# A change to a kernel

A Trainium2 kernel in Tile for eight cores. Each change is traced through the code before it is run; then its result is given, and at the end why.

## The inputs

From the reference program:

~~~python
kernel_name = 'mk_conv_attn_hybrid_d2_conv_nchw256_7828d5'
~~~

The reference program's inputs, by name, type and shape, before any split over the cores:

~~~text
x: bfloat16 [8, 256, 32, 32]
L0_conv_w_qkv: bfloat16 [256, 1536]
L0_conv_b_qkv: bfloat16 [1536]
L0_conv_w_out: bfloat16 [512, 256]
L0_conv_b_out: bfloat16 [256]
L1_attn_W: bfloat16 [256, 256]
L1_ffn_router_w: bfloat16 [8, 256]
L1_ffn_w1: bfloat16 [8, 256, 256]
L1_ffn_b1: bfloat16 [8, 256]
L1_ffn_w2: bfloat16 [8, 256, 256]
L1_ffn_b2: bfloat16 [8, 256]
~~~

## The kernel

This version passes the check below. Parts that the changes do not touch are left out, as marked.

~~~python
import concourse.bass as bass
import concourse.tile as tile
from concourse import mybir
from concourse.libnrt import PhysicalAddress, get_dma_mask_from_physical, logical_to_physical_core_id
F32 = mybir.dt.float32
BF16 = mybir.dt.bfloat16
ACTF = mybir.ActivationFunctionType
ALU = mybir.AluOpType
AX = mybir.AxisListType
GROUPS = [list(range(8))]
def input_shard_spec():
    return {"x": (("core_a", "core_b", "hbm"), None, None, None)}
def make_ident(nc, t):
    nc.gpsimd.memset(t, 0.0)
    nc.gpsimd.affine_select(
        out=t, in_=t, compare_op=ALU.not_equal, fill=1.0, base=0,
        pattern=[[-1, 128]], channel_multiplier=1,
    )
def kernel(tc, ins, outs):
# ... lines 20 to 28 left out
    with tc.tile_pool(name="const", bufs=1) as cp, \
         tc.tile_pool(name="ps", bufs=1, space=bass.MemoryType.PSUM) as pp:
        def big(n, dt=F32):
            return pp.tile([128, 4096 // (4 if dt == F32 else 2)], dt, name=n, tag="big", bufs=3)
        def mm(n, dt=F32):
            return pp.tile([128, 2048 // (4 if dt == F32 else 2)], dt, name=n, tag="mm", bufs=2)
        xT = cp.tile([128, 2, 1024], BF16, name="xT")
        wq = cp.tile([128, 2, 1536], BF16, name="wq")
        bq_st = cp.tile([128, 2, 64], BF16, name="bq_st")
        wz = cp.tile([128, 512], BF16, name="wz")
# ... lines 39 to 50 left out
        ident = cp.tile([128, 128], BF16, name="ident")
        make_ident(nc, ident[:])
        bv = cp.tile([128, 8, 64], BF16, name="bv")
        nc.gpsimd.dma_start(out=bv[:], in_=b_qkv.rearrange("(h t d) -> h t d", h=8, t=3)[:, 2, :].partition_broadcast(128))
        bo = cp.tile([128, 256], BF16, name="bo")
        nc.gpsimd.dma_start(out=bo[:], in_=b_out[:].partition_broadcast(128))
        wo = cp.tile([128, 8, 256], BF16, name="wo")
# ... lines 58 to 60 left out
        Wt = cp.tile([128, 2, 256], BF16, name="Wt")
        nc.sync.dma_start(out=Wt[:], in_=W.rearrange("(k p) d -> p k d", p=128))
        rb_st = cp.tile([128, 2, 256], BF16, name="rb_st")
# ... lines 64 to 66 left out
        b2t = cp.tile([128, 256], BF16, name="b2t")
        nc.gpsimd.memset(b2t[:], 0.0)
        nc.sync.dma_start(out=b2t[0:8, :], in_=b2[:])
        w1t = cp.tile([128, 8, 2, 256], BF16, name="w1t")
        w2t = cp.tile([128, 8, 2, 256], BF16, name="w2t")
        for e0 in range(0, 8, 2):
            nc.sync.dma_start(out=w1t[:, e0:e0 + 2], in_=w1[e0:e0 + 2].rearrange("e (k p) f -> p e k f", p=128))
            nc.sync.dma_start(out=w2t[:, e0:e0 + 2], in_=w2[e0:e0 + 2].rearrange("e (k p) f -> p e k f", p=128))
        neghalf = cp.tile([128, 8], F32, name="neghalf")
        nc.gpsimd.memset(neghalf[:], -0.5)
        rev = cp.tile([128, 4, 8], F32, name="rev")
        for e in range(8):
            nc.gpsimd.memset(rev[:, :, e:e + 1], float(8 - e))
        bqT = cp.tile([128, 24], F32, name="bqT")
        bq8 = cp.tile([128, 1], F32, name="bq8")
        rbT = cp.tile([128, 2, 2, 8], BF16, name="rbT")
        b1T = cp.tile([128, 2, 8], F32, name="b1T")
        ones = cp.tile([128, 128], F32, name="ones")
        nc.gpsimd.memset(ones[:], 1.0)
        half = cp.tile([128, 1], F32, name="half")
        nc.gpsimd.memset(half[:], 0.5)
        ibo = cp.tile([128, 128], BF16, name="ibo")
        nc.gpsimd.memset(ibo[:], 1.0 / 128)
# ... lines 90 to 100 stand in the diff
        k_sb = cp.tile([128, 8, 1024], BF16, name="k_sb")
        v_sb = cp.tile([128, 8, 512], BF16, name="v_sb")
        resT = cp.tile([128, 8, 512], BF16, name="resT")
        Z = cp.tile([128, 9, 8], F32, name="Z")
        shift = cp.tile([128, 1], F32, name="shift")
        sched = tc.manual_schedule(engines={PE, ACT, DVE, POOL})
        sched.__enter__()
        def proj_q(h, on_act=False):
            ps = mm("psq")
            for kc in range(2):
                for hf in range(2):
                    nc.tensor.matmul(ps[hf * 64:hf * 64 + 64, :], lhsT=wq5[:, kc, h, 0, :],
                                     rhs=xT[:, kc, hf * 512:hf * 512 + 512], start=kc == 0, stop=kc == 1)
            if on_act:
                nc.scalar.activation(out=q_sb[:, h, :], in_=ps[:], func=ACTF.Identity, bias=bq8[:], scale=0.125)
            else:
                nc.vector.tensor_scalar(out=q_sb[:, h, :], in0=ps[:], scalar1=bqT[:, 3 * h:3 * h + 1], scalar2=0.125, op0=ALU.add, op1=ALU.mult)
        def proj_k(h, hf):
            ps = mm("psk")
            for kc in range(2):
                for dup in range(2):
                    nc.tensor.matmul(ps[dup * 64:dup * 64 + 64, :], lhsT=wq5[:, kc, h, 1, :],
                                     rhs=xT[:, kc, hf * 512:hf * 512 + 512], start=kc == 0, stop=kc == 1)
            nc.vector.tensor_scalar(out=k_sb[:, h, hf * 512:hf * 512 + 512], in0=ps[:], scalar1=bqT[:, 3 * h + 1:3 * h + 2], scalar2=None, op0=ALU.add)
        def proj_v(jt):
            ps = mm("psv")
            for kc in range(2):
                nc.tensor.matmul(ps[:], lhsT=xT[:, kc, jt * 128:jt * 128 + 128], rhs=wq5[:, kc, :, 2, :], start=kc == 0, stop=kc == 1)
            nc.vector.tensor_tensor(out=v_sb[:, jt, :], in0=ps[:], in1=bv[:].rearrange("p h d -> p (h d)"), op=ALU.add)
        osum = {}
        def obank(c):
            t = osum[c // 2]
            o = (c % 2) * 256
            return (t[:, o:o + 256], t[:, 512 + o:512 + o + 256])
        def opre_a(p):
            t = osum[p] = big("osum")
            for hf in range(2):
                nc.tensor.matmul(t[:, hf * 512:hf * 512 + 512], lhsT=ibo[:], rhs=bo[:].unsqueeze(1).to_broadcast([128, 2, 256]), start=True, stop=False, skip_group_check=True)
        def opre_b(p):
            for c in (2 * p, 2 * p + 1):
                for hf in range(2):
                    nt = hf * 4 + c
                    for kc in range(2):
                        nc.tensor.matmul(obank(c)[hf][:, kc * 128:kc * 128 + 128], lhsT=xT[:, kc, nt * 128:nt * 128 + 128], rhs=ident[:], start=False, stop=False, skip_group_check=True)
        def oheads(p, hs):
            for c in (2 * p, 2 * p + 1):
                for h in hs:
                    for hf in range(2):
                        nc.tensor.matmul(obank(c)[hf], lhsT=resT[hf * 64:hf * 64 + 64, h, c * 128:c * 128 + 128], rhs=wo[hf * 64:hf * 64 + 64, h, :],
                                         start=False, stop=h == H - 1, skip_group_check=True)
        with tc.tile_pool(name="P", bufs=2) as Pp, tc.tile_pool(name="sm", bufs=2) as sp:
            wps = mm("warm")
            for i in range(10):
                nc.tensor.matmul(wps[:], lhsT=wz[:, 0:128], rhs=wz[:], start=True, stop=True)
            tp = mm("tp", BF16)
            nc.tensor.transpose(tp[:, 0:128], bq_st[:].rearrange("p a d -> p (a d)"), ident[:])
            nc.vector.tensor_copy(bqT[:], tp[:, 0:24])
            nc.vector.tensor_scalar(out=bq8[:], in0=bqT[:, 0:1], scalar1=0.125, scalar2=None, op0=ALU.mult)
            Ps, pvs, sct = {}, {}, {}
            zjunk = sp.tile([128, 512], BF16, name="zjunk", bufs=1)
            by_dve = lambda h, jt: 1 <= h <= 6 and jt in (1, 2, 3, 4)
            def qk(s):
# ... lines 163 to 165 left out
                ps = sct[s] = big("pss")
                for hf in range(2):
                    nc.tensor.matmul(ps[:, hf * 512:hf * 512 + 512], lhsT=k_sb[hf * 64:hf * 64 + 64, h, jt * 128:jt * 128 + 128],
                                     rhs=q_sb[hf * 64:hf * 64 + 64, h, :], start=True, stop=True)
# ... lines 170 to 173 left out
            def zsum(s):
                h, jt = divmod(s, 8)
                if by_dve(h, jt):
                    nc.vector.tensor_tensor_reduce(out=zjunk[:], in0=Ps[h][:, jt, 0:512], in1=Ps[h][:, jt, 512:1024], scale=1.0, scalar=0.0,
                                                   op0=ALU.add, op1=ALU.add, accum_out=Z[:, h, jt:jt + 1])
            def pv_scale(h):
                rz = sp.tile([128, 8], F32, name="rz")
                nc.vector.reciprocal(rz[:], Z[:, h, :])
                vs = sp.tile([128, 8, 64], BF16, name="vs")
                nc.vector.tensor_tensor(out=vs[:], in0=v_sb[:, :, h * 64:h * 64 + 64], in1=rz[:].unsqueeze(2).to_broadcast([128, 8, 64]), op=ALU.mult)
                pvs[h] = [vs, None]
            def pv_mm(h, jt, src=None):
                vs = pvs[h][0]
                if jt == 0:
                    pvs[h][1] = mm("pspv")
                acc = pvs[h][1]
                P = src if src is not None else Ps[h]
                for hf in range(2):
                    nc.tensor.matmul(acc[hf * 64:hf * 64 + 64, :], lhsT=vs[:, jt, :], rhs=P[:, jt, hf * 512:hf * 512 + 512],
# ... lines 193 to 197 left out
            def pv_few(h, j0, j1):
                if j0 == 0:
                    pvs[h] = [sp.tile([128, 8, 64], BF16, name="vs"), None]
                vs, n = pvs[h][0], j1 - j0
                rz = sp.tile([128, 8], F32, name="rz")
                nc.vector.reciprocal(rz[:, 0:n], Z[:, h, j0:j1])
                nc.vector.tensor_tensor(out=vs[:, j0:j1], in0=v_sb[:, j0:j1, h * 64:h * 64 + 64], in1=rz[:, 0:n].unsqueeze(2).to_broadcast([128, n, 64]), op=ALU.mult)
# ... lines 205 to 207 left out
            def l1_shift(step):
                if step == 0:
                    sq = sp.tile([128, 512], F32, name="sq", bufs=1)
# ... lines 211 to 213 left out
                if step == 1:
                    ssq = shf["ssq"] = sp.tile([128, 1], F32, name="ssq")
                    nc.vector.tensor_reduce(out=ssq[:], in_=shf["sq"][:], axis=AX.X, op=ALU.add)
                if step == 2:
                    ps = mm("pssq")
                    nc.tensor.matmul(ps[:, 0:1], lhsT=ones[:], rhs=shf["ssq"][:], start=True, stop=True)
                    tot = sp.tile([128, 1], F32, name="tot")
                    nc.vector.tensor_copy(tot[:], ps[:, 0:1])
                    root = sp.tile([128, 1], F32, name="root")
                    nc.gpsimd.tensor_tensor(out=root[:], in0=tot[:], in1=half[:], op=ALU.pow)
                    nc.gpsimd.tensor_scalar(out=shift[:], in0=root[:], scalar1=-3.2, scalar2=0.0, op0=ALU.mult, op1=ALU.add)
            def stage_small():
                tp = mm("tps", BF16)
                for i in range(2):
                    for k in range(2):
                        j = i * 2 + k
                        nc.tensor.transpose(tp[:, j * 128:j * 128 + 128], rb_st[:, i, k * 128:k * 128 + 128], ident[:])
                tpv = tp[:, 0:512].rearrange("p (i k e) -> p i k e", i=2, k=2)
# ... lines 232 to 299 left out
                        pv_few(7, 6, 7)
                        pv_few(7, 7, 8)
                        pv_out(7, parts=2)
                        opre_a(1)
                        oheads(0, [7])
                        opre_b(1)
                        oheads(1, range(8))
        lp = tc.alloc_tile_pool(name="late", bufs=1, reuse_waits="tile")
        t1 = lp.tile([128, 8, 256], F32, name="t1")
        t2 = t1
        xn = lp.tile([128, 8, 258], BF16, name="xn")
# ... lines 311 to 317 stand in the diff
        rs1 = lp.tile([128, 8], F32, name="rs1")
        nm1 = lp.tile([128, 8], F32, name="nm1")
        st2 = lp.tile([128, 8, 2], F32, name="st2")
        rs2 = lp.tile([128, 8], F32, name="rs2")
        nm2 = lp.tile([128, 8], F32, name="nm2")
        RZ = lp.tile([128, 8], F32, name="RZ")
# ... lines 324 to 332 stand in the diff
                ve = sp.tile([128, 2], F32, name="ve")
                nc.vector.tensor_scalar(out=ve[:], in0=st[:, sl, 1], scalar1=eps, scalar2=None, op0=ALU.add)
                nc.gpsimd.tensor_tensor(out=rs[:, sl], in0=ve[:], in1=neghalf[:, 0:2], op=ALU.pow)
            def negmean(st, rs, nm, sl):
                nc.vector.scalar_tensor_tensor(out=nm[:, sl], in0=st[:, sl, 0], scalar=-1.0, in1=rs[:, sl], op0=ALU.mult, op1=ALU.mult)
            def norm_a(dst, src, nm, rs, nt):
                nc.scalar.activation(out=dst, in_=src, func=ACTF.Identity, bias=nm[:, nt:nt + 1], scale=rs[:, nt:nt + 1])
            def norm_v(dst, src, st, rs, nt):
                nc.vector.tensor_scalar(out=dst, in0=src, scalar1=st[:, nt, 0:1], scalar2=rs[:, nt:nt + 1], op0=ALU.subtract, op1=ALU.mult)
            def pos(nt):
                return (nt % 4) * 2 + nt // 4
            def nat(j):
                return (j % 2) * 4 + j // 2
            def stats2(srcs, st, nts):
                b6 = [sp.tile([128, 6], F32, name="b6") for _ in srcs]
                for t, src in zip(b6, srcs):
                    nc.vector.bn_stats(t[:], src)
                for t, nt in zip(b6, nts):
                    nc.vector.bn_aggr(st[:, nt, :], t[:])
            def mid(fast):
                cs = lambda c: slice(c, 8, 4)
                tps, zps = {}, {}
                zps[0] = big("zpa")
                def warm(t, n):
# ... lines 357 to 367 stand in the diff
                    for hf in range(2):
                        for k in range(2):
                            nc.tensor.transpose(tps[c][:, (k * 2 + hf) * 128:(k * 2 + hf) * 128 + 128], xn[:, hf * 4 + c, k * 128:k * 128 + 128], ident[:])
                def xevac(c):
                    nc.vector.tensor_copy(xnT[:, :, c * 256:c * 256 + 256], tps[c][:, 0:512].rearrange("p (k n) -> p k n", k=2))
                def zproj(c):
                    zp = zps[c // 2][:, (c % 2) * 512:(c % 2) * 512 + 512]
                    for d in range(2):
                        for k in range(2):
                            nc.tensor.matmul(zp[:, d * 256:d * 256 + 256], lhsT=Wt[:, k, d * 128:d * 128 + 128], rhs=xnT[:, k, c * 256:c * 256 + 256], start=k == 0 and d == 0, stop=k == 1 and d == 1, skip_group_check=True)
                def zevac(c, act):
                    zp = zps[c // 2][:, (c % 2) * 512:(c % 2) * 512 + 512]
                    o, i = zT[:, :, c * 256:c * 256 + 256], zp.rearrange("p (d n) -> p d n", d=2)
                    if act:
# ... lines 382 to 427 stand in the diff
                for i in range(2):
                    j = 2 * mp + i
                    for k in range(2):
                        nc.tensor.matmul(S[:, i * 512:i * 512 + 512], lhsT=zT[:, k, j * 128:j * 128 + 128], rhs=xnT[:, k, h * 512:h * 512 + 512], start=k == 0, stop=k == 1)
            def s_exp(mp, h):
                nc.scalar.activation(out=PT[:, 2 * mp:2 * mp + 2, h * 512:h * 512 + 512], in_=ss[mp, h][:].rearrange("p (i n) -> p i n", i=2), func=ACTF.Exp, bias=shift[:])
# ... lines 434 to 458 stand in the diff
                if fast:
                    s_all(1, 1)
                y_mm(0, [3])
                if fast:
                    s_all(2, 1)
                    s_all(3, 1)
            def y_out(n0):
                for nt in (n0, n0 + 1):
                    nc.vector.reciprocal(RZ[:, nt:nt + 1], ys[nt][:, 256:257])
                    nc.vector.scalar_tensor_tensor(out=t2[:, nt, :], in0=ys[nt][:, 0:256], scalar=RZ[:, nt:nt + 1], in1=t1[:, nt, :], op0=ALU.mult, op1=ALU.add)
            def y_stats(n0):
                nts = (n0, n0 + 1)
# ... lines 471 to 484 stand in the diff
                        nc.tensor.transpose(tp[:, (k * 2 + i) * 128:(k * 2 + i) * 128 + 128], xbs[GT[g][i0 + i]][:, k * 128:k * 128 + 128], ident[:])
                o, s = xn2T[g][:, :, i0 * 128:i0 * 128 + 256], tp[:, 0:512].rearrange("p (k n) -> p k n", k=2)
                if act:
                    nc.scalar.copy(out=o, in_=s)
                else:
                    nc.vector.tensor_copy(o, s)
            B3 = [128, 4, 8]
            def bc(t):
                return t.unsqueeze(2).to_broadcast(B3)
            rt = {}
            def router_a(g):
                ps = big("psl")
                for i in range(4):
                    for k in range(2):
                        nc.tensor.matmul(ps[:, i * 8:i * 8 + 8], lhsT=xn2T[g][:, k, i * 128:i * 128 + 128], rhs=rbT[:, 0, k, :], start=(i == 0 and k == 0), stop=(i == 3 and k == 1), skip_group_check=True)
                psv = ps[:, 0:32].rearrange("p (t e) -> p t e", t=4)
                m4 = sp.tile([128, 4], F32, name="m4")
                d = sp.tile(B3, F32, name="d")
                nc.vector.tensor_reduce(out=m4[:], in_=psv, axis=AX.X, op=ALU.max)
                nc.vector.tensor_tensor(out=d[:], in0=psv, in1=bc(m4[:]), op=ALU.subtract)
                rt[g] = d
            def router_b(g):
                d = rt[g]
                th = sp.tile(B3, F32, name="th")
                nc.scalar.activation(out=th[:], in_=d[:], func=ACTF.Tanh, scale=0.5)
                key = sp.tile(B3, F32, name="key")
                nc.vector.scalar_tensor_tensor(out=key[:], in0=rev[:], scalar=2e-6, in1=d[:], op0=ALU.mult, op1=ALU.add)
                v8 = sp.tile(B3, F32, name="v8")
                for i in range(4):
                    nc.vector.max(out=v8[:, i, :], in_=key[:, i, :])
                den = sp.tile(B3, F32, name="den")
                nc.vector.tensor_scalar(out=den[:], in0=th[:], scalar1=-1.0, scalar2=1.0, op0=ALU.mult, op1=ALU.add)
                sel = sp.tile(B3, F32, name="sel")
                nc.vector.tensor_tensor(out=sel[:], in0=key[:], in1=v8[:, :, 1:2].to_broadcast(B3), op=ALU.is_ge)
                nc.vector.reciprocal(den[:], den[:])
                E = sp.tile(B3, F32, name="E")
                nc.vector.scalar_tensor_tensor(out=E[:], in0=th[:], scalar=1.0, in1=den[:], op0=ALU.add, op1=ALU.mult)
                s4 = sp.tile([128, 4], F32, name="s4")
                nc.vector.tensor_tensor(out=sel[:], in0=sel[:], in1=E[:], op=ALU.mult)
                nc.vector.tensor_reduce(out=s4[:], in_=E[:], axis=AX.X, op=ALU.add)
                dn = sp.tile([128, 4], F32, name="dn")
                nc.vector.tensor_reduce(out=dn[:], in_=sel[:], axis=AX.X, op=ALU.add)
                nc.vector.scalar_tensor_tensor(out=dn[:], in0=s4[:], scalar=1e-12, in1=dn[:], op0=ALU.mult, op1=ALU.max)
                nc.vector.reciprocal(dn[:], dn[:])
                nc.vector.tensor_tensor(out=cw[g][:, :, 0:8], in0=sel[:], in1=bc(dn[:]), op=ALU.mult)
            def router_c(g):
                tp = mm("tpc", BF16)
                for i in range(4):
                    nc.tensor.transpose(tp[:, i * 128:i * 128 + 128], cw[g][:, i, :], ident[:])
                nc.vector.tensor_copy(cT[g][:], tp[:, 0:512])
            def router_d(g):
# ... lines 536 to 544 stand in the diff
                    for k in range(2):
                        nc.tensor.matmul(hp[:, f * 512:f * 512 + 512], lhsT=w1t[:, e, k, f * 128:f * 128 + 128], rhs=xn2T[g][:, k, :], start=k == 0, stop=k == 1)
                for f in range(2):
                    nc.scalar.activation(out=gelu_t(g, e)[:, f, :], in_=hp[:, f * 512:f * 512 + 512], func=ACTF.Gelu, bias=b1T[:, f, e:e + 1])
# ... lines 549 to 565 stand in the diff
                    y_stats(n0)
                for n0 in (0, 4):
# ... lines 568 to 595 stand in the diff
                nc.vector.tensor_reduce(out=f4[:, 1:2], in_=zf, axis=AX.X, op=ALU.min)
                nc.vector.tensor_scalar(out=f4[:, 4:5], in0=f4[:, 0:1], scalar1=1e33, scalar2=None, op0=ALU.is_gt)
                nc.vector.scalar_tensor_tensor(out=f4[:, 5:6], in0=f4[:, 1:2], scalar=1e-26, in1=f4[:, 4:5], op0=ALU.is_lt, op1=ALU.max)
            def check_b():
                nc.vector.tensor_reduce(out=f4[:, 2:3], in_=RZ[:], axis=AX.X, op=ALU.max)
                nc.vector.tensor_reduce(out=f4[:, 3:4], in_=RZ[:], axis=AX.X, op=ALU.min)
                nc.vector.scalar_tensor_tensor(out=f4[:, 6:7], in0=f4[:, 2:3], scalar=1e26, in1=f4[:, 5:6], op0=ALU.is_gt, op1=ALU.max)
                nc.vector.scalar_tensor_tensor(out=f4[:, 7:8], in0=f4[:, 3:4], scalar=1e-33, in1=f4[:, 6:7], op0=ALU.is_lt, op1=ALU.max)
            def check_c():
                ps = mm("psf")
                nc.tensor.matmul(ps[0:1, 0:1], lhsT=f4[:, 7:8], rhs=ones[:, 0:1], start=True, stop=True)
                nc.vector.tensor_copy(flag[:], ps[0:1, 0:1])
            def l0_safe():
                for h in range(H):
                    nmx = sp.tile([128, 8], F32, name="nmx")
                    for jt in range(8):
                        S = big("S0")
                        for hf in range(2):
                            nc.tensor.matmul(S[:, hf * 512:hf * 512 + 512], lhsT=k_sb[hf * 64:hf * 64 + 64, h, jt * 128:jt * 128 + 128],
                                             rhs=q_sb[hf * 64:hf * 64 + 64, h, :], start=True, stop=True)
                        nc.vector.tensor_reduce(out=nmx[:, jt:jt + 1], in_=S[:], axis=AX.X, op=ALU.max, negate=True)
# ... lines 617 to 623 stand in the diff
                        pv_mm(h, jt, PT)
                    pv_out(h)
            def l1_safe():
                for j in range(8):
                    S = big("S1")
                    for hf in range(2):
                        for k in range(2):
# ... lines 631 to 649 stand in the diff
                    opre_b(p)
                    oheads(p, range(8))
                mid(False)
# ... lines 653 to 683 stand in the diff
                        me = arm.pa.phys
                        if rank == 0:
                            total = 0
                            for r in range(1, 8):
                                src = logical_to_physical_core_id(base + r, arm.node_id_4, trn_type="TRN2")
                                total += bin(get_dma_mask_from_physical(src, me)).count("1")
                            tcc.wait_entry_barrier(synchronizes=[every[i][:]])
                            tcc.wait_inc(tcc.sems[i], total, acquire=[every[i][:]])
                        else:
                            dst = logical_to_physical_core_id(base, arm.node_id_4, trn_type="TRN2")
                            pa = PhysicalAddress.from_phys(dst, node_id=arm.node_id_4)
                            tcc.remote_dma(
                                every[i][:, rank - 1], ob[i][:],
# ... lines 697 to 735 stand in the diff
~~~

## The check

Each version is built for the chip and then run in the instruction-level simulator with its race detector on. The run must end, and the outputs must be finite and agree with the reference within bounds. A version can fail by a data race, a semaphore race, a deadlock, NaN or inf, wrong values, a read of memory that it has not written, or a refusal by the build. The simulator fills memory that was never written with NaN and refuses most reads of bytes that still belong to an earlier tile. Tile gives a tile its slot at its first write; tiles of one tag take their slots in the order in which the code first writes them, while other ready work may be reordered; a deadlock over slots is found when the kernel is built.

## Change 1, to the kernel above

~~~diff
--- before.py
+++ after.py
@@ -90,11 +90,11 @@
         cw = [cp.tile([128, 4, 128], BF16, name=f"cw{g}") for g in range(2)]
         for g in range(2):
             nc.gpsimd.memset(cw[g][:], 0.0)
-        PIECES = [(0, 256, (0, 1)), (512, 256, (0, 1)), (256, 256, (0, 1)), (768, 256, (0,)), (768, 256, (1,))]
+        PIECES = [(0, (0, 1), 0), (0, (0, 1), 1), (1, (0, 1), 0), (1, (0,), 1), (1, (1,), 1)]
         GT = [(0, 1, 4, 5), (2, 3, 6, 7)]
         every = []
-        for i, (_, ln, ds) in enumerate(PIECES):
-            ev = cp.tile([128, 7, len(ds), ln], BF16, name=f"every{i}")
+        for i, (_, qs, _) in enumerate(PIECES):
+            ev = cp.tile([128, 7, len(qs), 256], BF16, name=f"every{i}")
             nc.gpsimd.memset(ev[:], 0.0)
             every.append(ev)
         q_sb = cp.tile([128, 8, 512], BF16, name="q_sb")
@@ -311,7 +311,7 @@
         nc.gpsimd.memset(xn[:, :, 256:258], 1.0)
         xnT = lp.tile([128, 2, 1024], BF16, name="xnT")
         zT = lp.tile([128, 2, 1024], BF16, name="zT")
-        PT = lp.tile([128, 8, 1024], BF16, name="PT", tag="PT")
+        PT = lp.tile([128, 8, 1024], BF16, name="PT")
         xn2T = [lp.tile([128, 2, 512], BF16, name=f"xn2T{g}") for g in range(2)]
         u = lp.tile([128, 8, 256], BF16, name="u")
         st1 = lp.tile([128, 8, 2], F32, name="st1")
@@ -324,9 +324,10 @@
         ge = [lp.tile([128, 2, 512], BF16, name=f"ge{e}") for e in range(8)]
         cbc = [lp.tile([128, 8, 512], BF16, name=f"cbc{g}") for g in range(2)]
         cT = [lp.tile([128, 512], BF16, name=f"cT{g}") for g in range(2)]
-        ob = [lp.tile([128, len(ds), ln], BF16, name=f"ob{i}") for i, (_, ln, ds) in enumerate(PIECES)]
+        ob = [lp.tile([128, len(qs), 256], BF16, name=f"ob{i}") for i, (_, qs, _) in enumerate(PIECES)]
+        ge1 = lp.tile([128, 8, 2, 512], BF16, name="ge1")
         flag = lp.tile([1, 1], mybir.dt.int32, name="flag")
-        with tc.tile_pool(name="wk", bufs=2) as wp, tc.tile_pool(name="sm1", bufs=4) as sp, \
+        with tc.tile_pool(name="sm1", bufs=3) as sp, \
              tc.tile_pool(name="dr", bufs=1, space=bass.MemoryType.DRAM) as dp:
             cd = [dp.tile([8, 512], BF16, name=f"cd{g}") for g in range(2)]
             def rstd(st, rs, sl, eps):
@@ -357,11 +358,14 @@
                     for i in range(n):
                         nc.tensor.matmul(t[:, 0:512], lhsT=wz[:, 0:128], rhs=wz[:], start=True, stop=True)
                 def st(c):
-                    stats2(obank(c), st1, (c, c + 4))
+                    stats2([t1[:, c, :], t1[:, c + 4, :]], st1, (c, c + 4))
                     rstd(st1, rs1, cs(c), 1e-5)
                 def xnorm(c):
-                    negmean(st1, rs1, nm1, cs(c))
-                    norm_a(xn[:, c, 0:256], t1[:, c, :], nm1, rs1, c)
+                    if c < 2:
+                        negmean(st1, rs1, nm1, cs(c))
+                        norm_a(xn[:, c, 0:256], t1[:, c, :], nm1, rs1, c)
+                    else:
+                        norm_v(xn[:, c, 0:256], t1[:, c, :], st1, rs1, c)
                     norm_v(xn[:, c + 4, 0:256], t1[:, c + 4, :], st1, rs1, c + 4)
                 def xtrans(c):
                     tps[c] = mm("tpa", BF16)
@@ -382,46 +386,47 @@
                         nc.scalar.copy(out=o, in_=i)
                     else:
                         nc.vector.tensor_copy(o, i)
-                def t1copy(p):
-                    for hf in range(2):
-                        n0 = hf * 4 + 2 * p
-                        nc.scalar.copy(out=t1[:, n0:n0 + 2, :], in_=osum[p][:, hf * 512:hf * 512 + 512].rearrange("p (a n) -> p a n", a=2))
-                warm(zps[0], 2)
+                def t1copy(c):
+                    nc.scalar.copy(out=t1[:, c:c + 5:4, :], in_=osum[c // 2][:].rearrange("p (h n) -> p h n", h=2)[:, :, (c % 2) * 256:(c % 2) * 256 + 256])
+                t1copy(0)
+                t1copy(1)
                 st(0)
                 st(1)
-                t1copy(0)
+                warm(zps[0], 2)
                 xnorm(0)
                 xtrans(0)
                 warm(zps[0], 1)
                 xnorm(1)
                 xevac(0)
                 xtrans(1)
+                t1copy(2)
                 st(2)
                 xevac(1)
                 zproj(0)
                 zevac(0, True)
                 zproj(1)
                 zevac(1, True)
+                t1copy(3)
                 st(3)
                 if fast:
-                    s_mm(0, 0)
-                    s_mm(1, 0)
-                t1copy(1)
-                if fast:
-                    s_exp(0, 0)
+                    s_all(0, 0)
+                    s_all(1, 0)
+                y_alloc_b(0)
                 xnorm(2)
                 xtrans(2)
+                if fast:
+                    y_mm(0, [0], (2, 4))
                 xevac(2)
-                if fast:
-                    s_exp(1, 0)
                 xnorm(3)
                 xtrans(3)
-                xevac(3)
                 zps[1] = big("zpb")
                 zproj(2)
                 zevac(2, False)
+                if fast:
+                    y_mm(0, [1], (2, 4))
+                xevac(3)
                 zproj(3)
-                zevac(3, True)
+                zevac(3, False)
             ys, ss = {}, {}
             def s_mm(mp, h):
                 S = ss[mp, h] = big("S")
@@ -434,25 +439,24 @@
             def s_all(mp, h):
                 s_mm(mp, h)
                 s_exp(mp, h)
-            def y_mm(h, mps):
+            def y_mm(h, mps, r=(0, 4)):
                 for mp in mps:
-                    for nt in GT[h]:
+                    for nt in GT[h][r[0]:r[1]]:
                         for j in (2 * mp, 2 * mp + 1):
                             nc.tensor.matmul(ys[nt], lhsT=PT[:, j, pos(nt) * 128:pos(nt) * 128 + 128], rhs=xn[:, nat(j), 0:257], start=j == 0, stop=j == 7)
-            def y_alloc(h):
+            def y_alloc_a(h):
                 for nt in GT[h][:2]:
                     ys[nt] = mm("psy")[:, 0:257]
+            def y_alloc_b(h):
                 t = big("psyb")
                 for i, nt in enumerate(GT[h][2:]):
                     ys[nt] = t[:, i * 512:i * 512 + 257]
             def l1_a(fast):
                 if fast:
                     s_all(2, 0)
-                y_alloc(0)
-                y_mm(0, [0])
-                if fast:
                     s_all(3, 0)
-                y_mm(0, [1])
+                y_alloc_a(0)
+                y_mm(0, [0, 1], (0, 2) if fast else (0, 4))
                 if fast:
                     s_all(0, 1)
                 y_mm(0, [2])
@@ -471,14 +475,14 @@
                 stats2([t2[:, nt, :] for nt in nts], st2, nts)
                 rstd(st2, rs2, slice(n0, n0 + 2), 1e-5)
             def resid(nt):
-                nc.gpsimd.tensor_tensor(out=u[:, nt, :], in0=t2[:, nt, :], in1=xbs[nt][:], op=ALU.add)
-            xbs = [lp.tile([128, 256], BF16, name=f"xb{nt}") for nt in range(8)]
+                nc.gpsimd.tensor_tensor(out=u[:, nt, :], in0=t2[:, nt, :], in1=xbs[nt], op=ALU.add)
+            xbs = [zT[:, nt // 4, (nt % 4) * 256:(nt % 4) * 256 + 256] for nt in range(8)]
             def norm2(nt, act):
                 xb = xbs[nt]
                 if act:
-                    norm_a(xb[:], t2[:, nt, :], nm2, rs2, nt)
+                    norm_a(xb, t2[:, nt, :], nm2, rs2, nt)
                 else:
-                    norm_v(xb[:], t2[:, nt, :], st2, rs2, nt)
+                    norm_v(xb, t2[:, nt, :], st2, rs2, nt)
             def trans2(g, i0, tp, act):
                 for i in range(2):
                     for k in range(2):
@@ -536,9 +540,9 @@
                 nc.sync.dma_start(out=cd[g][:], in_=cT[g][0:8, :])
                 for e in range(0, 8, 2):
                     nc.sync.dma_start(out=cbc[g][:, e:e + 2], in_=cd[g][e:e + 2, :].partition_broadcast(128))
-            ge1 = []
+            ya = {}
             def gelu_t(g, e):
-                return ge[e][:] if g == 0 else ge1[0][:, e]
+                return ge[e][:] if g == 0 else ge1[:, e]
             def up(g, e):
                 hp = big("hp")
                 for f in range(2):
@@ -549,17 +553,47 @@
             def scale(g, e):
                 t = gelu_t(g, e)
                 nc.vector.tensor_tensor(out=t, in0=t, in1=cbc[g][:, e, :].unsqueeze(1).to_broadcast([128, 2, 512]), op=ALU.mult)
-            def down(g, q, e, dst, first):
-                for d, ps in dst:
-                    for f in range(2):
-                        nc.tensor.matmul(ps, lhsT=w2t[:, e, f, d * 128:d * 128 + 128], rhs=gelu_t(g, e)[:, f, q * 256:q * 256 + 256],
-                                         start=(e == 0 and f == 0 and d == first), stop=False, skip_group_check=True)
-            def finish(g, q, dst):
-                for d, ps in dst:
-                    for i in range(2):
-                        nt = GT[g][q * 2 + i]
-                        nc.tensor.matmul(ps[:, i * 128:i * 128 + 128], lhsT=u[:, nt, d * 128:d * 128 + 128], rhs=ident[:], start=False, stop=False, skip_group_check=True)
-                    nc.tensor.matmul(ps, lhsT=b2t[:, d * 128:d * 128 + 128], rhs=cT[g][:, q * 256:q * 256 + 256], start=False, stop=True, skip_group_check=True)
+            def down(g, e, d, ps, cols, stop=False):
+                for f in range(2):
+                    nc.tensor.matmul(ps, lhsT=w2t[:, e, f, d * 128:d * 128 + 128], rhs=gelu_t(g, e)[:, f, cols],
+                                     start=False, stop=stop and f == 1, skip_group_check=True)
+            def base(g, d, ps, q0, n):
+                nc.tensor.matmul(ps, lhsT=b2t[:, d * 128:d * 128 + 128], rhs=cT[g][:, q0 * 256:q0 * 256 + n], start=True, stop=False, skip_group_check=True)
+                for i in range(n // 128):
+                    nc.tensor.matmul(ps[:, i * 128:i * 128 + 128], lhsT=u[:, GT[g][q0 * 2 + i], d * 128:d * 128 + 128], rhs=ident[:], start=False, stop=False, skip_group_check=True)
+            ALLC = slice(0, 512)
+            def moe_a():
+                for e in range(6, 8):
+                    up(0, e)
+                tpb = [mm("tpb", BF16) for _ in range(2)]
+                for nt in (2, 3, 6, 7):
+                    norm2(nt, False)
+                trans2(1, 0, tpb[0], False)
+                trans2(1, 2, tpb[1], False)
+                for nt in GT[0]:
+                    resid(nt)
+                for e in range(2):
+                    scale(0, e)
+                router_a(1)
+                router_b(1)
+                for e in range(2, 8):
+                    scale(0, e)
+                for nt in GT[1]:
+                    resid(nt)
+                ya[0] = mm("ya")
+                base(0, 0, ya[0][:], 0, 512)
+                for e in range(8):
+                    down(0, e, 0, ya[0][:], ALLC, e == 7)
+                    up(1, e)
+                    if e == 3:
+                        router_c(1)
+                        router_d(1)
+                for e in range(8):
+                    scale(1, e)
+                ya[1] = mm("ya")
+                base(0, 1, ya[1][:], 0, 512)
+                for e in range(8):
+                    down(0, e, 1, ya[1][:], ALLC, e == 7)
             def tail(main):
                 for n0 in (0, 4):
                     y_out(n0)
@@ -568,28 +602,30 @@
                     negmean(st2, rs2, nm2, slice(n0, n0 + 1))
                     norm2(n0, True)
                     norm2(n0 + 1, False)
-                y_alloc(1)
+                y_alloc_a(1)
+                y_alloc_b(1)
                 y_mm(1, range(3))
                 tpa, tpb = big("tpa", BF16), big("tpb", BF16)
                 trans2(0, 0, tpa, True)
                 trans2(0, 2, tpb, False)
                 y_mm(1, [3])
                 router_a(0)
+                y_out(6)
                 router_b(0)
+                up(0, 0)
+                up(0, 1)
+                router_c(0)
+                router_d(0)
                 y_out(2)
-                y_out(6)
-                up(0, 0)
                 if main:
                     check_b()
                     check_c()
-                up(0, 1)
-                router_c(0)
-                if main:
-                    rvs.append(nc.values_load(flag[0:1, 0:1], min_val=0, max_val=128))
+                y_stats(6)
                 y_stats(2)
-                y_stats(6)
-                for e in range(2, 6):
-                    up(0, e)
+                up(0, 2)
+                up(0, 3)
+                up(0, 4)
+                up(0, 5)
             def check_a():
                 zf = Z[:, 0:8].rearrange("p a b -> p (a b)")
                 nc.vector.tensor_reduce(out=f4[:, 0:1], in_=zf, axis=AX.X, op=ALU.max)
@@ -617,7 +653,7 @@
                         nc.scalar.activation(out=PT[:, jt, :], in_=S[:], func=ACTF.Exp, bias=nmx[:, jt:jt + 1], accum_out=Z[:, h, jt:jt + 1])
                     rz = sp.tile([128, 8], F32, name="rzs")
                     nc.vector.reciprocal(rz[:], Z[:, h, :])
-                    vs = wp.tile([128, 8, 64], BF16, name="vss", bufs=1)
+                    vs = u[:, 0:2, :].rearrange("p a (b d) -> p (a b) d", d=64)
                     nc.vector.tensor_tensor(out=vs[:], in0=v_sb[:, :, h * 64:h * 64 + 64], in1=rz[:].unsqueeze(2).to_broadcast([128, 8, 64]), op=ALU.mult)
                     pvs[h] = [vs, None]
                     for jt in range(8):
@@ -631,19 +667,20 @@
                             nc.tensor.matmul(S[:, hf * 512:hf * 512 + 512], lhsT=xnT[:, k, j * 128:j * 128 + 128], rhs=zT[:, k, hf * 512:hf * 512 + 512], start=k == 0, stop=k == 1)
                     nmx = sp.tile([128, 1], F32, name="nmx1")
                     nc.vector.tensor_reduce(out=nmx[:], in_=S[:], axis=AX.X, op=ALU.max, negate=True)
-                    Pn = wp.tile([128, 1024], BF16, name="Pn", bufs=1)
+                    Pn = u[:, 4:8, :].rearrange("p a n -> p (a n)")
                     nc.scalar.activation(out=Pn[:], in_=S[:], func=ACTF.Exp, bias=nmx[:])
                     tp = mm("tpp", BF16)
                     for m in range(8):
                         nc.tensor.transpose(tp[:, m * 128:m * 128 + 128], Pn[:, m * 128:m * 128 + 128], ident[:])
                     nc.vector.tensor_copy(PT[:, :, j * 128:j * 128 + 128], tp[:].rearrange("p (m n) -> p m n", m=8))
             f4 = lp.tile([128, 8], F32, name="f4")
-            rvs = []
             mid(True)
             check_a()
             l1_a(True)
             tail(True)
-            with tc.If(rvs[0] != 0, preferred_fallthrough_block=True):
+            moe_a()
+            rv = nc.values_load(flag[0:1, 0:1], min_val=0, max_val=128)
+            with tc.If(rv != 0, preferred_fallthrough_block=True):
                 l0_safe()
                 for p in range(2):
                     opre_a(p)
@@ -653,31 +690,12 @@
                 l1_safe()
                 l1_a(False)
                 tail(False)
-            router_d(0)
-            for nt in (2, 3, 6, 7):
-                norm2(nt, False)
-            for nt in GT[0]:
-                resid(nt)
-            up(0, 6)
-            tpb = mm("tpb", BF16)
-            trans2(1, 0, tpb, False)
-            up(0, 7)
-            tpb = mm("tpb", BF16)
-            trans2(1, 2, tpb, False)
-            router_a(1)
-            for e in range(2):
-                scale(0, e)
-            router_b(1)
-            for nt in GT[1]:
-                resid(nt)
-            for e in range(2, 8):
-                scale(0, e)
+                moe_a()
             sched.__exit__(None, None, None)
-            ge1.append(lp.tile([128, 8, 2, 512], BF16, name="ge1", tag="PT"))
             ov = out.rearrange("b (d p) h w -> p b d (h w)", p=128)
             with tc.collective(replica_groups=GROUPS, shared_outs=[ev[:] for ev in every], sems=len(PIECES)) as tcc:
                 def send(i):
-                    n0, ln, ds = PIECES[i]
+                    g, qs, d = PIECES[i]
                     for arm in tc.SwitchCoreId([mybir.EngineType.Pool]):
                         rank = arm.logical % 8
                         base = arm.logical - rank
@@ -697,39 +715,27 @@
                                 remote_sem=tcc.sems[i], pid=pa.pnc, routing_id=pa.rid,
                                 dma_engine_mask=get_dma_mask_from_physical(me, dst),
                             )
-                    for j, d in enumerate(ds):
-                        eng = nc.sync if d == 0 else nc.scalar
-                        eng.dma_start(out=ov[:, 0, d, n0:n0 + ln], in_=ob[i][:, j, :])
-                        eng.dma_start(out=ov[:, 1:8, d, n0:n0 + ln], in_=every[i][:, :, j, :])
+                    for j, q in enumerate(qs):
+                        n0 = g * 256 + q * 512
+                        eng = nc.sync if j == 0 else nc.scalar
+                        eng.dma_start(out=ov[:, 0, d, n0:n0 + 256], in_=ob[i][:, j, :])
+                        eng.dma_start(out=ov[:, 1:8, d, n0:n0 + 256], in_=every[i][:, :, j, :])
                 with tc.manual_schedule(engines={PE, ACT, DVE}):
-                    def piece(i, dsts, g, q):
-                        finish(g, q, dsts)
-                        for j, (d, ps) in enumerate(dsts):
-                            nc.scalar.copy(out=ob[i][:, j, :], in_=ps)
+                    def piece(i, ps):
+                        nc.scalar.copy(out=ob[i][:].rearrange("p q n -> p (q n)"), in_=ps)
                         send(i)
-                    def both(t):
-                        return [(0, t[:, 0:256]), (1, t[:, 256:512])]
-                    ya = both(mm("ya"))
+                    piece(0, ya[0][:])
+                    piece(1, ya[1][:])
+                    yc = mm("yc")
+                    base(1, 0, yc[:], 0, 512)
+                    yd = big("yd")
+                    for q in range(2):
+                        base(1, 1, yd[:, q * 512:q * 512 + 256], q, 256)
                     for e in range(8):
-                        down(0, 0, e, ya, 0)
-                        up(1, e)
-                        if e == 3:
-                            router_c(1)
-                            router_d(1)
-                    piece(0, ya, 0, 0)
-                    for e in range(8):
-                        scale(1, e)
-                    ya = both(mm("ya"))
-                    for e in range(8):
-                        down(0, 1, e, ya, 0)
-                    piece(1, ya, 0, 1)
-                    ya = both(mm("ya"))
-                    for e in range(8):
-                        down(1, 0, e, ya, 0)
-                    piece(2, ya, 1, 0)
-                    for d in range(2):
-                        ya = [(d, mm("yc")[:, 0:256])]
+                        down(1, e, 0, yc[:], ALLC, e == 7)
+                    piece(2, yc[:])
+                    for q in range(2):
                         for e in range(8):
-                            down(1, 1, e, ya, d)
-                        piece(3 + d, ya, 1, 1)
+                            down(1, e, 1, yd[:, q * 512:q * 512 + 256], slice(q * 256, q * 256 + 256), e == 7)
+                        piece(3 + q, yd[:, q * 512:q * 512 + 256])
         lp.release()
~~~

### Trace

1. The diff, hunk by hunk.
 - `PIECES` becomes (g, qs, d); the `every` tiles have the same sizes in a new layout.
 - `PT` loses its tag. `ge1` becomes a tile of its own (16384 B). `wk` goes, and `sm1` drops from 4 to 3 bufs.
 - `mid`: `t1copy` per c, stats from `t1`, `s_mm` and `s_exp` joined into `s_all`, partial `y_mm` moved in, `y_alloc_b(0)` early.
 - `y_alloc` splits into `y_alloc_a` (two `mm` tiles) and `y_alloc_b` (one `big`). `l1_a` is reordered.
 - `xbs` become views of `zT`.
 - `down`/`finish` become `down`/`base`, and `moe_a` is new with `ya` (tag `mm`).
 - `tail` is reordered around `y_out`, `router_c` and the checks.
 - `vss` and `Pn` become views of `u`.
 - `moe_a` runs before the If and inside it; `ya` is read after the If. The send loop and pieces are rewritten.

2. `PIECES`. Piece 0 = (0,(0,1),0) is g=0, d=0, both halves, so n0 = 0 and 512. Piece 2 has g=1, so n0 = 256 and 768. Pieces 3 and 4 have one q each. `n0 = g * 256 + q * 512` agrees with GT[1] = (2,3,6,7): q=0 is tiles 2,3 (columns 256..511), q=1 is tiles 6,7 (768..1023). All 1024 columns of both d are covered once. Closed.

3. `t1copy(c)`. `t1[:, c:c+5:4, :]` gives c and c+4; for c=3, 3:8:4 gives 3 and 7. The source takes `(c % 2) * 256` from each 512 half, the same halves that `obank(c)` returns. Shapes are both [128,2,256]. `st(c)` reads `t1` after the copy. For c≥2 `nm1` is not written, and only `norm_v`, which uses `st1` and `rs1`, reads statistics there. Closed.

4. `big` slots in `mid(True)`: osum0, osum1 and zpa fill the three. S(0,0) can take osum0's slot, because `t1copy(1)` is its last reader. S(1,0) takes the slot of zpa (last read by `zevac(1, True)`) or of osum1 (last read by `t1copy(3)`); both readers precede the exps on ACT. psyb takes the third, and zpb takes S(0,0)'s after `s_exp(0,0)`. psyb then stays while two slots rotate. No cycle.

5. Early `y_mm(0, [0], (2, 4))`: j = 0,1; nt = 4,5 with pos 1 and 3, so PT columns lie below 512, written by `s_exp(0,0)`. rhs is `xn[:, nat(j)]`, tiles 0 and 4, from `xnorm(0)`. mp=1 reads tiles 1 and 5, from `xnorm(1)`. The two outputs start at columns 0 and 512, different banks, so the clearing of `has_written` by a start (a whole 2 KiB bank, by the Trainium skill's PSUM page) does not touch the other group. `l1_a` does nt 0,1 for mp 0,1 and then all four for mp 2,3. Closed.

6. `mm` slots in `mid`: four `tpa` tiles, each freed by its `xevac`. PE issues xtrans(2) after xtrans(1), and DVE runs xevac(0) and xevac(1) before xevac(2). `y_alloc_a(0)` gets both slots after xevac(2) and xevac(3). Closed.

7. `tail(True)`, the `mm` tag with bufs=2. `y_out(0)` frees ys[0] and ys[1]. Then `y_alloc_a(1)` makes `ys[nt] = mm("psy")[:, 0:257]` for GT[1][:2] = 2 and 3. `y_mm(1, range(3))` first writes both, so both `mm` slots are occupied: one by ys[2], one by ys[3]. Tiles 6 and 7 are in the `big` tile psyb.

8. What frees ys[2] and ys[3]? Only `y_out(2)`: `nc.vector.reciprocal(RZ[:, nt:nt + 1], ys[nt][:, 256:257])` and the following `scalar_tensor_tensor`, on DVE. The new order is
 `router_a(0)`, `y_out(6)`, `router_b(0)`, `up(0, 0)`, `up(0, 1)`, `router_c(0)`, `router_d(0)`, `y_out(2)`.
 `y_out(6)` frees psyb, a `big` slot, and no `mm` slot.

9. `router_c(0)` has `tp = mm("tpc", BF16)`, four PE transposes into it, then `nc.vector.tensor_copy(cT[g][:], tp[:, 0:512])`. It needs a third `mm` tile while two are live. The PE transposes wait for the release of ys[2] or ys[3], which needs DVE's `y_out(2)`. On DVE the `cT` copy stands before `y_out(2)`, and that copy waits for the transposes. Cycle: tpc slot → `y_out(2)` → cT copy → transposes → tpc slot.

10. Can DVE run `y_out(2)` first? `sched = tc.manual_schedule(engines={PE, ACT, DVE, POOL})` is still open, its exit coming after the If, so DVE follows the code's order; the Trainium skill's PSUM page also calls the VectorE queue strict FIFO. Can another tile release an `mm` slot? The tag has only two slots and both hold ys tiles. The removed order ran `y_out(2)` and `y_out(6)` ahead of `check_c` and `router_c`, which freed both slots; the new one moves `y_out(2)` behind `router_c`. The suspicion stands: a deadlock on every schedule.

11. `big` in the same stretch: psyb, tpa, tpb; psl follows tpa's evacuation on ACT, and hp uses what tpb and psyb release. No second cycle there.

12. `xbs` on `zT`: `zT[:, nt // 4, (nt % 4) * 256 ...]` covers 2×1024 exactly. `s_mm(3, 1)` is the last read of `zT` before `norm2` writes, and `resid` reads before any new `zproj`. The views of `u` in the safe path precede `resid`'s rewriting in the second `moe_a`. Closed.

13. `ya` across the If. The inner `moe_a()` rebinds `ya[0]` and `ya[1]`, so `piece(0, ya[0][:])` reads tiles first written inside a branch that the normal run skips. The main pass's tiles have no reader. Whether the slots coincide is not fixed by the printed lines. This is a possible later fault: G or F.

14. Space, printed tiles only, bytes per partition. `cp`: weights and constants 36352 + 1160, cw 2048, every 28672, q/k/v/res 8192+16384+8192+8192, Z and shift 292: 109484. `late`: t1 8192, xn 4128, xnT and zT 8192, PT 16384, xn2T 4096, u 4096, small 288, ge 16384, cbc 16384, cT 2048, ob 4096, ge1 16384, f4 and flag 36: 100708. `sm1`: about 1044 × 3 = 3132. The sum is about 213324 against 212992 for 208 KiB, which the Trainium skill gives as approximate. A refusal for space is therefore possible, but not settled by a difference of a few hundred bytes against an approximate limit.

15. Weighing. The cycle of steps 7 to 10 rests on printed lines only and holds on every schedule, and the build finds it while giving slots. The space total is borderline, and the `ya` read comes only after a build that succeeds. The forecast is a deadlock over the `mm` slots at `router_c(0)` in `tail(True)`, with a refusal for space as the second possibility.

Verdict before the run: it deadlocks (chance of passing: 5 in 100).

### Result

The version deadlocked.

~~~text
concourse.bass_interp.DeadlockException: Deadlock detected!
Tile tpc_1333 (needed by I-1334, InstMatmult from kernel.py::537) is waiting for a slot of tag 'mm' of pool 'ps' (bufs=2); all of that tag's slots are held by psy_1231, psy_1232.
If the tiles on a line above must be live at the same time, raise bufs= for their tag or give some of them another tag.
Core 0, ins I-1335, InstMatmult from kernel.py::537 deadlocked waiting for instruction I-1334, InstMatmult from kernel.py::537 to start in instruction I-1335
Core 0, ins I-1336, InstMatmult from kernel.py::537 deadlocked waiting for instruction I-1335, InstMatmult from kernel.py::537 to start in instruction I-1336
Core 0, ins I-1338, InstTensorCopy from kernel.py::538 deadlocked waiting for instruction I-1334, InstMatmult from kernel.py::537 to complete in instruction I-1338
Core 0, ins I-1338, InstTensorCopy from kernel.py::538 deadlocked waiting for instruction I-1336, InstMatmult from kernel.py::537 to complete in instruction I-1338
Core 0, ins I-1338, InstTensorCopy from kernel.py::538 deadlocked waiting for instruction I-1337, InstMatmult 
~~~

## Trying a fix

Steps 7 to 10 found it: tpc_1333, wanted by I-1334 (line 537), lacks the slots of psy_1231 and psy_1232. `y_out(2)` must precede `router_c(0)`. Step 13's `ya` reads are mended too: `moe_a` itself copies both tiles into `ob`. The message is cut after I-1337.

~~~diff
--- before.py
+++ after.py
@@ -595,4 +595,6 @@
                 for e in range(8):
                     down(0, e, 1, ya[1][:], ALLC, e == 7)
+                for i in range(2):
+                    nc.scalar.copy(out=ob[i][:].rearrange("p q n -> p (q n)"), in_=ya[i][:])
             def tail(main):
                 for n0 in (0, 4):
@@ -615,7 +617,7 @@
                 up(0, 0)
                 up(0, 1)
+                y_out(2)
                 router_c(0)
                 router_d(0)
-                y_out(2)
                 if main:
                     check_b()
@@ -725,6 +727,6 @@
                         nc.scalar.copy(out=ob[i][:].rearrange("p q n -> p (q n)"), in_=ps)
                         send(i)
-                    piece(0, ya[0][:])
-                    piece(1, ya[1][:])
+                    send(0)
+                    send(1)
                     yc = mm("yc")
                     base(1, 0, yc[:], 0, 512)
~~~

`y_out(2)` now releases both psy tiles before the `tpc` transposes, so that cycle is gone; `psf`, `tpb` and `ya` then rotate through two slots. The copies end each pass's use of `ya` inside it, and `ob` keeps the right values whichever way the If goes. No tile is added. The borderline space total of step 14 and faults in left-out lines or in the rewritten safe path remain the main risks. Chance of passing: 77 in 100.

The patched version deadlocked.

~~~text
concourse.bass_interp.DeadlockException: Deadlock detected!
Tile ge1_1003 (needed by I-1497, InstActivation from kernel.py::552) is waiting for a slot of tag 'ge1' (without tag= or offset=, a tile's tag is its name) of pool 'late' (bufs=1); all of that tag's slots are held by ge1_987.
Tile hp_1519 (needed by I-1520, InstMatmult from kernel.py::550) is waiting for a slot of tag 'big' of pool 'ps' (bufs=3); all of that tag's slots are held by hp_1492, hp_1501, hp_1510.
If the tiles on a line above must be live at the same time, raise bufs= for their tag or give some of them another tag.
Core 0, ins I-1498, InstActivation from kernel.py::552 deadlocked waiting for instruction I-1497, InstActivation from kernel.py::552 to start in instruction I-1498
[cut]
~~~

### A second try, on top of the first

The `tpc` cycle is gone; a second deadlock that it hid now shows. A tile's tag is its name here. The list `ge` makes a tile called `ge1` for e = 1, and the change adds the [128, 8, 2, 512] tile `name="ge1"` to the same pool of bufs=1, so ge1_1003 waits for ge1_987. `up(1, 0)` writes the new tile (I-1497), while `down(0, 1, ...)` still has to read `ge[1]`, so nothing can release it. The three `hp` slots then fill behind the stalled gelu. The printed message ends in a cut. The repair must part the two. A rename alone adds 2048 bytes to the tight total of step 14, because the shared slot was sized to the larger tile. `ge[1]` can instead lie on `xnT`, whose last reader, `s_mm(3, 1)`, comes before `up(0, 1)`, and which `mid(False)` rewrites whole. No other printed name in `late` repeats.

~~~diff
--- before.py
+++ after.py
@@ -322,5 +322,5 @@
         nm2 = lp.tile([128, 8], F32, name="nm2")
         RZ = lp.tile([128, 8], F32, name="RZ")
-        ge = [lp.tile([128, 2, 512], BF16, name=f"ge{e}") for e in range(8)]
+        ge = [xnT[:, :, 0:512] if e == 1 else lp.tile([128, 2, 512], BF16, name=f"ge{e}") for e in range(8)]
         cbc = [lp.tile([128, 8, 512], BF16, name=f"cbc{g}") for g in range(2)]
         cT = [lp.tile([128, 512], BF16, name=f"cT{g}") for g in range(2)]
~~~

Only the large tile now bears the tag `ge1`, so its first write waits for nobody, and the pool keeps the size that the last build accepted. The view has the shape [128, 2, 512] and is dead before the safe path rewrites `xnT`; nothing after the If reads it. What remains is the code beyond the old stall: the If with its second `moe_a`, the sends and the last pieces, where a third fault may wait. Chance of passing: 80 in 100.

The patched version passed the check.

The run confirms that the `mm` and `ge1` deadlocks are gone; the patched version was not run on a chip. The patch cures both faults. It gives up a tile of its own for `ge[1]`; a distinct name for the large tile was another way to part the two, if the space allows it. Step 14 already counts `ge` and `ge1` apart, so a rename would add 2048 bytes to the built size, not to its total. No run shows whether the `ob` hunk was needed.

## Why change 1 failed

The message gives the deciding rule: a tile waits while all slots of its tag are held. The fixed DVE order comes from `manual_schedule`. Before the change, `y_out(2)` preceded `router_c(0)`, which protected the same lines.

The second fault follows the same rule through a name: a tile without `tag=` or `offset=` takes its name as its tag, and such tiles with equal names in one pool share `bufs` slots. Before the change, the large tile had `tag="PT"`, which kept it apart from the tile for e = 1.

On a chip. The build stops while the instructions are being ordered, so no program exists and nothing reaches a chip.

The trace in hindsight. The forecast of a deadlock at `router_c(0)` was right, and steps 8 to 10 decided it. The trace did not see the second cycle: step 1 calls `ge1` a tile of its own, but its name shared a slot with the list's tile for e = 1. Step 14 counts the two apart; with one slot its sum falls by 2048 to 211276 bytes, below 212992. The builds raised no refusal for space. Step 13's doubt about `ya` across the If stays open: the patched version copies both tiles into `ob` inside `moe_a`, and no run tested the change without that.

To carry over. When a change moves the last use of tiles that fill a tag, in PSUM or SBUF, behind the first write of another tile of that tag, count the live slots at that write and check whether the releasing instruction itself waits, by the fixed order of an engine or by data, for something that needs the new tile. When a change drops a `tag=` or adds a tile, expand the formatted names of the pool and look for an equal one, then check whether the tiles that share it must be live at the same time.
